# A change to a kernel

A Trainium2 kernel in Tile for eight cores. Each change is traced through the code before it is run; then its result is given, and at the end why.

## The inputs

From the reference program:

~~~python
kernel_name = 'mk_prb_d1_jaxref_r8_2b400a'
_drawn_inputs = setup_float32
def setup_float32(seed: int=0):
    np.random.seed(seed)
    _w = jnp.asarray
    def _L0_attn_setup():
        import jax, jax.numpy as jnp
        import numpy as np
        B, S, D, H, F = (4, 1024, 128, 16, 64)
        DK = D // H
        EPS = 1e-06
        def _heads(x, W, b):
            y = jnp.einsum('bsd,de->bse', x, W) + b
            return y.reshape(x.shape[0], x.shape[1], H, DK).transpose(0, 2, 1, 3)
        key = jax.random.key(0)
        ks = jax.random.split(key, 6)
        scale = 1.0 / np.sqrt(D)
        x = jax.random.normal(ks[0], (B, S, D), dtype=jnp.float32)
        Wq = jax.random.normal(ks[1], (D, D), dtype=jnp.float32) * scale
        Wk = jax.random.normal(ks[2], (D, D), dtype=jnp.float32) * scale
        Wv = jax.random.normal(ks[3], (D, D), dtype=jnp.float32) * scale
        Wo = jax.random.normal(ks[4], (D, D), dtype=jnp.float32) * scale
        rw = jax.random.normal(ks[5], (H, DK, F), dtype=jnp.float32) / np.sqrt(DK)
        zb = jnp.zeros((D,), dtype=jnp.float32)
        return {'x': x, 'Wq': Wq, 'bq': zb, 'Wk': Wk, 'bk': zb, 'Wv': Wv, 'bv': zb, 'Wo': Wo, 'bo': zb, 'rw': rw}
    _L0_attn_in = _L0_attn_setup()
    def _L0_ffn_setup():
        import jax, jax.numpy as jnp
        import numpy as np
        E, H, I = (8, 128, 512)
        B, S = (4, 256)
        key = jax.random.key(0)
        k0, k1, k2, k3 = jax.random.split(key, 4)
        s = 0.02
        return {'hidden_states': jax.random.normal(k0, (B, S, H), dtype=jnp.float32), 'w1': jax.random.normal(k1, (E, H, I), dtype=jnp.float32) * s, 'b1': jnp.zeros((E, I), dtype=jnp.float32), 'w2': jax.random.normal(k2, (E, I, H), dtype=jnp.float32) * s, 'b2': jnp.zeros((E, H), dtype=jnp.float32), 'wr': jax.random.normal(k3, (H, E), dtype=jnp.float32) * s, 'br': jnp.zeros((E,), dtype=jnp.float32)}
    _L0_ffn_in = _L0_ffn_setup()
    _d = {'L0_attn_x': _L0_attn_in['x'], 'L0_attn_Wq': _L0_attn_in['Wq'], 'L0_attn_bq': _L0_attn_in['bq'], 'L0_attn_Wk': _L0_attn_in['Wk'], 'L0_attn_bk': _L0_attn_in['bk'], 'L0_attn_Wv': _L0_attn_in['Wv'], 'L0_attn_bv': _L0_attn_in['bv'], 'L0_attn_Wo': _L0_attn_in['Wo'], 'L0_attn_bo': _L0_attn_in['bo'], 'L0_attn_rw': _L0_attn_in['rw'], 'L0_ffn_w1': _L0_ffn_in['w1'], 'L0_ffn_b1': _L0_ffn_in['b1'], 'L0_ffn_w2': _L0_ffn_in['w2'], 'L0_ffn_b2': _L0_ffn_in['b2'], 'L0_ffn_wr': _L0_ffn_in['wr'], 'L0_ffn_br': _L0_ffn_in['br']}
    _x0 = _d['L0_attn_x']
    _d['L0_attn_x'] = jax.random.normal(jax.random.fold_in(jax.random.key(0), 1), (16, 256, 128), dtype=_x0.dtype)
    del _x0
    return _d
def setup_float32(seed=0):
    import zlib
    import numpy as np
    out = dict(_drawn_inputs(seed))
    spreads = {'L0_attn_bq': (0.0, 0.8),
     'L0_attn_bk': (0.0, 0.8),
     'L0_attn_bv': (0.0, 0.1),
     'L0_attn_bo': (0.0, 0.1),
     'L0_ffn_b1': (0.0, 0.636),
     'L0_ffn_b2': (0.0, 0.1),
     'L0_ffn_br': (0.0, 0.1)}
    factors = {}
    for name, (base, spread) in spreads.items():
        noise = np.random.default_rng([zlib.crc32(name.encode()), seed]).standard_normal(out[name].shape)
        drawn = base * np.exp(spread * noise) if base else spread * noise
        out[name] = jnp.asarray(drawn.astype(out[name].dtype))
    for name, factor in factors.items():
        out[name] = (out[name] * factor).astype(out[name].dtype)
    return out
def setup_inputs():
    return {k: jnp.asarray(v).astype(jnp.bfloat16) for k, v in setup_float32(0).items()}
~~~

## The kernel

This version passes the check below.

~~~python
import concourse.bass as bass
import concourse.tile as tile
from concourse import mybir
from concourse.libnrt import ArmIdentity, get_dma_mask_from_physical
F32 = mybir.dt.float32
F16 = mybir.dt.float16
BF = mybir.dt.bfloat16
I32 = mybir.dt.int32
U16 = mybir.dt.uint16
ACTF = mybir.ActivationFunctionType
OP = mybir.AluOpType
AX = mybir.AxisListType
PE, ACT, DVE = mybir.EngineType.PE, mybir.EngineType.Activation, mybir.EngineType.DVE
POOL, SP = mybir.EngineType.Pool, mybir.EngineType.SP
EPS = 1e-6
def input_shard_spec():
    return {"L0_attn_x": (("core_a", "core_b", "hbm"), None, None)}
def kernel(tc, ins, outs):
    nc = tc.nc
    x = ins["L0_attn_x"]
    out = outs[0]
    phys_of = {ArmIdentity(k, n=128).logical: ArmIdentity(k, n=128).pa for k in range(128)}
    with (
        tc.tile_pool(name="w", bufs=1) as wp,
        tc.tile_pool(name="ps", bufs=8, space=bass.MemoryType.PSUM) as pp,
    ):
        def sb(shape, dt, name):
            return wp.tile(shape, dt, name=name)
        def mm(shape=(128, 512), dt=F32, name="mm"):
            return pp.tile(list(shape), dt, name=name, tag="mm")
        order = tc.manual_schedule(engines={PE, ACT, DVE, POOL, SP})
        order.__enter__()
        xs = sb([128, 4, 128], BF, "xs")
        wr = sb([128, 8], BF, "wr")
        rwl = sb([128, 64], BF, "rwl")
        brb = sb([128, 8], BF, "brb")
        bqk = sb([128, 2], BF, "bqk")
        bvb = sb([128, 128], BF, "bvb")
        b1p = sb([128, 512], BF, "b1p")
        b2z = sb([128, 4, 128], BF, "b2z")
        MT = sb([128, 128], BF, "MT")
        ones = sb([128, 128], BF, "ones")
        epst = sb([128, 1], F32, "epst")
        dum = sb([128, 2], F32, "dum")
        nc.vector.memset(epst[:], 1e-5)
        nc.scalar.activation(out=dum[:, 0:1], in_=epst[:], func=ACTF.Sqrt)
        nc.vector.memset(ones[:], 1.0)
        nc.vector.memset(b1p[:], 0.0)
        nc.vector.memset(b2z[:], 0.0)
        MG = sb([128, 128], BF, "MG")
        nc.gpsimd.memset(MG[:], 0.0)
        nc.gpsimd.memset(MG[:, 32:33], 1.0)
        w1 = sb([128, 8, 512], BF, "w1")
        w2 = sb([128, 8, 512], BF, "w2")
        W = {k: sb([128, 128], BF, k) for k in ("Wk", "Wq", "Wv", "Wo")}
        def ldw(k):
            nc.sync.dma_start(out=W[k][:], in_=ins["L0_attn_" + k][:, :])
        nc.sync.dma_start(out=xs[:].rearrange("p (b j) d -> p b (j d)", b=2), in_=x.rearrange("b (p j) d -> p b (j d)", p=128))
        def bcast(k, n):
            return ins[k].rearrange("(o d) -> o d", o=1).to_broadcast([128, n])
        def up_w(a, b):
            nc.sync.dma_start(out=w1[:, a:b, :], in_=ins["L0_ffn_w1"][a:b].rearrange("e k i -> k e i"))
        with nc.allow_non_contiguous_dma(reason="bias columns"):
            nc.sync.dma_start(out=wr[:], in_=ins["L0_ffn_wr"][:, :])
            nc.sync.dma_start(out=brb[:], in_=bcast("L0_ffn_br", 8))
            ldw("Wk")
            up_w(0, 2)
            nc.sync.dma_start(out=rwl[:], in_=ins["L0_attn_rw"].rearrange("h k f -> (h k) f"))
            nc.sync.dma_start(out=bqk[:, 1:2], in_=ins["L0_attn_bk"].rearrange("(p o) -> p o", o=1))
            ldw("Wq")
            nc.sync.dma_start(out=bqk[:, 0:1], in_=ins["L0_attn_bq"].rearrange("(p o) -> p o", o=1))
        up_w(2, 4)
        ldw("Wv")
        nc.sync.dma_start(out=b1p[0:8, :], in_=ins["L0_ffn_b1"][:, :])
        up_w(4, 6)
        nc.sync.dma_start(out=b1p[32:40, :], in_=ins["L0_ffn_b1"][:, :])
        nc.sync.dma_start(out=bvb[:], in_=bcast("L0_attn_bv", 128))
        up_w(6, 8)
        ldw("Wo")
        for g in range(2):
            nc.sync.dma_start(out=w2[:, g * 4:g * 4 + 4, :].rearrange("p e (c d) -> p e c d", c=4), in_=ins["L0_ffn_w2"][g * 4:g * 4 + 4].rearrange("e (p c) d -> p e c d", p=128))
        for c in range(4):
            nc.sync.dma_start(out=b2z[8 * c:8 * c + 8, c, :], in_=ins["L0_ffn_b2"][:, :])
        nc.sync.dma_start(out=b2z[32:33, :, :], in_=ins["L0_attn_bo"].rearrange("(o c d) -> o c d", o=1, c=1).to_broadcast([1, 4, 128]))
        w1v = w1[:].rearrange("k e (p c) -> k e c p", c=4)
        w2v = w2[:].rearrange("p e (c d) -> p e c d", c=4)
        b1v = b1p[:].rearrange("k (p c) -> k c p", c=4)
        ltp = sb([128, 4, 128], BF, "ltp")
        nc.vector.memset(ltp[:], 0.0)
        mean = sb([128, 128], BF, "mean")
        nc.vector.memset(mean[:], 1.0 / 128)
        epsm = sb([128, 128], BF, "epsm")
        nc.vector.memset(epsm[:], EPS)
        vaug = sb([128, 4, 16, 9], BF, "vaug")
        nc.vector.memset(vaug[:].rearrange("p c h d -> p (c h) d")[:, :, 8:9], 1.0)
        ident = sb([128, 128], BF, "ident")
        nc.gpsimd.memset(ident[:], 1.0)
        nc.gpsimd.affine_select(out=ident[:], in_=ident[:], pattern=[[-1, 128]], compare_op=OP.is_equal, fill=0.0, base=0, channel_multiplier=1)
        ec = sb([128, 2, 8], F32, "ec")
        nc.gpsimd.iota(ec[:], pattern=[[1, 2], [1, 8]], base=0, channel_multiplier=0, allow_small_or_imprecise_dtypes=True)
        tri = sb([128, 128], BF, "tri")
        nc.gpsimd.memset(tri[:], 1.0)
        nc.gpsimd.affine_select(out=tri[:], in_=tri[:], pattern=[[1, 128]], compare_op=OP.is_gt, fill=0.0, base=0, channel_multiplier=-1)
        hm = sb([128, 16], BF, "hm")
        nc.gpsimd.memset(hm[:], 1.0)
        nc.gpsimd.affine_select(out=hm[:], in_=hm[:], pattern=[[-8, 16]], compare_op=OP.is_ge, fill=0.0, base=0, channel_multiplier=1)
        nc.gpsimd.affine_select(out=hm[:], in_=hm[:], pattern=[[8, 16]], compare_op=OP.is_ge, fill=0.0, base=7, channel_multiplier=-1)
        m2 = sb([128, 2], F32, "m2")
        nc.gpsimd.memset(m2[:], 1.0)
        nc.gpsimd.affine_select(out=m2[:, 0:1], in_=m2[:, 0:1], pattern=[[0, 1]], compare_op=OP.is_gt, fill=0.0, base=64, channel_multiplier=-1)
        nc.gpsimd.affine_select(out=m2[:, 1:2], in_=m2[:, 1:2], pattern=[[0, 1]], compare_op=OP.is_ge, fill=0.0, base=-64, channel_multiplier=1)
        sgn = sb([128, 1], F32, "sgn")
        nc.gpsimd.memset(sgn[:], 1.0)
        nc.gpsimd.affine_select(out=sgn[:], in_=sgn[:], pattern=[[0, 1]], compare_op=OP.is_ge, fill=-1.0, base=31, channel_multiplier=-1)
        cst = sb([128, 2, 8], BF, "cst")
        nc.gpsimd.memset(cst[:], 4.0)
        nc.gpsimd.memset(cst[:, 0, 0:7], 0.0)
        neg = sb([128, 128], BF, "neg")
        nc.gpsimd.memset(neg[:], -1.0)
        sd = sb([1, 2, 3], F32, "sd")
        nc.gpsimd.memset(sd[:, 0, :], 1.0)
        nc.gpsimd.memset(sd[:, 1, :], -1.0)
        vals = sb([1, 22], I32, "vals")
        vf = sb([1, 22], F32, "vf")
        nc.gpsimd.memset(vf[:, 20:21], 1.0)
        nc.gpsimd.memset(vf[:, 21:22], -1.0)
        iot = sb([128, 512], F16, "iot")
        nc.gpsimd.iota(iot[:], pattern=[[1, 512]], base=0, channel_multiplier=0, allow_small_or_imprecise_dtypes=True)
        h4 = sb([128, 4], BF, "h4")
        nc.gpsimd.tensor_tensor(out=h4[:], in0=hm[:, 0:4], in1=hm[:, 4:8], op=OP.add)
        junk = mm()
        def warm(n):
            for _ in range(n):
                nc.tensor.matmul(junk[:, 0:128], lhsT=ones[:], rhs=ones[:], start=True, stop=True)
        warm(18)
        xTp = [mm((128, 256), BF) for _ in range(2)]
        xT = sb([128, 512], BF, "xT")
        for b in range(2):
            for c in range(2):
                nc.tensor.transpose(xTp[b][:, c * 128:(c + 1) * 128], xs[:, 2 * b + c, :], ident[:])
            nc.scalar.activation(out=xT[:, b * 256:(b + 1) * 256], in_=xTp[b][:], func=ACTF.Copy)
        lp = mm((128, 8))
        nc.tensor.matmul(lp[:], lhsT=ones[:], rhs=wr[:], start=True, stop=True)
        lq = mm((128, 4, 8))
        warm(7)
        st = sb([128, 4, 6], F32, "st")
        mv = sb([128, 4, 2], F32, "mv")
        for c in range(4):
            nc.vector.bn_stats(out=st[:, c, :], in_=xs[:, c, :])
        for c in range(4):
            nc.vector.bn_aggr(out=mv[:, c, :], in_=st[:, c, :])
        mw = sb([128, 4, 8], F32, "mw")
        nc.vector.tensor_tensor(out=mw[:], in0=mv[:, :, 0:1].to_broadcast([128, 4, 8]), in1=lp[:].unsqueeze(1).to_broadcast([128, 4, 8]), op=OP.mult)
        sg = sb([128, 4], F32, "sg")
        L = sb([128, 4, 8], F32, "L")
        rstd = sb([128, 4], F32, "rstd")
        nmr = sb([128, 4], F32, "nmr")
        nc.scalar.activation(out=sg[:], in_=mv[:, :, 1], func=ACTF.Sqrt, bias=epst[:, 0:1])
        nc.scalar.activation(out=dum[:, 1:2], in_=epst[:], func=ACTF.Gelu)
        for c in range(4):
            nc.tensor.matmul(lq[:, c, :], lhsT=xT[:, c * 128:(c + 1) * 128], rhs=wr[:], start=True, stop=True)
        nc.vector.tensor_tensor(out=mw[:], in0=lq[:], in1=mw[:], op=OP.subtract)
        nc.vector.tensor_tensor(out=L[:], in0=brb[:].unsqueeze(1).to_broadcast([128, 4, 8]), in1=sg[:].unsqueeze(2).to_broadcast([128, 4, 8]), op=OP.mult)
        nc.vector.reciprocal(out=rstd[:], in_=sg[:])
        xnTp = mm(dt=BF)
        m8 = sb([128, 4, 8], F32, "m8")
        ix = sb([128, 4, 8], U16, "ix")
        M = sb([128, 4, 8], BF, "M")
        nc.vector.tensor_tensor(out=L[:], in0=L[:], in1=mw[:], op=OP.add)
        nc.vector.scalar_tensor_tensor(out=nmr[:], in0=mv[:, :, 0], scalar=-1.0, in1=rstd[:], op0=OP.mult, op1=OP.mult)
        xn = sb([128, 4, 128], BF, "xn")
        for c in (2, 3):
            nc.gpsimd.tensor_scalar(out=xn[:, c, :], in0=xs[:, c, :], scalar1=rstd[:, c:c + 1], scalar2=nmr[:, c:c + 1], op0=OP.mult, op1=OP.add)
        nc.scalar.activation(out=xn[:, 1, :], in_=xs[:, 1, :], func=ACTF.Identity, bias=nmr[:, 1:2], scale=rstd[:, 1:2])
        warm(8)
        warm(3)
        nc.gpsimd.tensor_tensor(out=h4[:], in0=h4[:], in1=hm[:, 8:12], op=OP.add)
        nc.gpsimd.tensor_tensor(out=h4[:], in0=h4[:], in1=hm[:, 12:16], op=OP.add)
        BD = sb([128, 4, 64], BF, "BD")
        nc.gpsimd.tensor_tensor(out=BD[:], in0=rwl[:].unsqueeze(1).to_broadcast([128, 4, 64]), in1=h4[:].unsqueeze(2).to_broadcast([128, 4, 64]), op=OP.mult)
        bd = BD[:].rearrange("p h f -> p (h f)")
        for c in range(4):
            nc.vector.max(out=m8[:, c, :], in_=L[:, c, :])
        for c in range(4):
            nc.vector.max_index(out=ix[:, c, :], in_max=m8[:, c, :], in_values=L[:, c, :])
        nc.vector.tensor_scalar(out=xn[:, 0, :], in0=xs[:, 0, :], scalar1=rstd[:, 0:1], scalar2=nmr[:, 0:1], op0=OP.mult, op1=OP.add)
        nc.vector.tensor_tensor(out=ltp[:].rearrange("p c (a e) -> p c a e", a=4)[:, :, 0:2, 0:8], in0=ix[:, :, 0:1].unsqueeze(3).to_broadcast([128, 4, 2, 8]), in1=ec[:].unsqueeze(1).to_broadcast([128, 4, 2, 8]), op=OP.is_lt)
        nc.vector.tensor_tensor(out=M[:], in0=ix[:, :, 0:1].to_broadcast([128, 4, 8]), in1=ec[:, 0, :].unsqueeze(1).to_broadcast([128, 4, 8]), op=OP.is_equal)
        xnT = sb([128, 512], BF, "xnT")
        g = sb([128, 4], F32, "g")
        nc.vector.tensor_tensor(out=g[:], in0=m8[:, :, 0], in1=m8[:, :, 1], op=OP.subtract)
        nc.vector.tensor_tensor(out=g[:], in0=g[:], in1=rstd[:], op=OP.mult)
        qT = sb([128, 512], BF, "qT")
        kT = sb([128, 512], BF, "kT")
        kp = sb([128, 4, 1024], BF, "kp")
        qp = sb([128, 8, 512], BF, "qp")
        kvb = sb([128, 2, 8, 2, 9], BF, "kvb")
        att = sb([128, 4, 16, 8], BF, "att")
        va = vaug[:].rearrange("p c h d -> p c (h d)")
        def proj(t, wn, i):
            p = mm()
            nc.tensor.matmul(p[:], lhsT=W[wn][:], rhs=xnT[:], start=True, stop=True)
            nc.scalar.activation(out=t[:], in_=p[:], func=ACTF.Identity, bias=bqk[:, i:i + 1])
        def vproj():
            p = mm()
            for c in range(4):
                nc.tensor.matmul(p[:, c * 128:(c + 1) * 128], lhsT=xnT[:, c * 128:(c + 1) * 128], rhs=W["Wv"][:], start=True, stop=True)
            return lambda: nc.vector.tensor_tensor(out=vaug[:, :, :, 0:8], in0=p[:].rearrange("p (c h d) -> p c h d", c=4, d=8), in1=bvb[:].rearrange("p (h d) -> p h d", d=8).unsqueeze(1).to_broadcast([128, 4, 16, 8]), op=OP.add)
        def relu(o, i, act, eps):
            if act:
                nc.scalar.activation(out=o, in_=i, func=ACTF.Relu)
            else:
                nc.vector.tensor_scalar(out=o, in0=i, scalar1=0.0, scalar2=EPS if eps else None, op0=OP.max, op1=OP.add if eps else OP.bypass)
        def kfeat(b, on):
            ps = [mm((128, 2, 256)) for _ in range(4)]
            for c in range(2):
                for r in range(4):
                    t = (2 * b + c) * 128
                    nc.tensor.matmul(ps[r][:, c, :], lhsT=kT[32 * r:32 * r + 32, t:t + 128], rhs=bd[32 * r:32 * r + 32, :], start=True, stop=True, skip_group_check=True)
            assert on in ("dada", "adad")
            kplain.append(on.index("a"))
            return [lambda r=r: relu(kp[:, 2 * b:2 * b + 2, r * 256:(r + 1) * 256], ps[r][:], on[r] == "a", True) for r in range(4)]
        kplain = []
        def qfeat(k, on):
            ps = [mm() for _ in range(4)]
            for r in range(4):
                nc.tensor.matmul(ps[r][:], lhsT=bd[32 * r:32 * r + 32, k * 128:(k + 1) * 128], rhs=qT[32 * r:32 * r + 32, :], start=True, stop=True)
            assert on == "dada"
            return [lambda r=r: relu(qp[:, 2 * r + k, :], ps[r][:], on[r] == "a", True) for r in range(4)]
        def run(fs):
            for f in fs:
                f()
        def kvmat(b):
            kvp = mm((128, 144))
            r = kplain[b]
            for c in (2 * b, 2 * b + 1):
                nc.tensor.matmul(kvp[:].rearrange("p (r d) -> p r d", d=36)[:, r::2, :], lhsT=epsm[:], rhs=va[:, c, :].rearrange("p (r d) -> p r d", d=36)[:, r::2, :], start=(c == 2 * b), stop=False, skip_group_check=True)
            for c in (2 * b, 2 * b + 1):
                for j in range(8):
                    nc.tensor.matmul(kvp[:, j * 18:(j + 1) * 18], lhsT=kp[:, c, j * 128:(j + 1) * 128], rhs=va[:, c, j * 18:(j + 1) * 18], start=False, stop=(j == 7 and c == 2 * b + 1), skip_group_check=True)
            nc.vector.tensor_tensor(out=kvb[:, b], in0=kvp[:].rearrange("p (j t d) -> p j t d", t=2, d=9), in1=m2[:].unsqueeze(1).unsqueeze(3).to_broadcast([128, 8, 2, 9]), op=OP.mult)
        def qkv(b):
            kb = kvb[:, b].rearrange("p j t d -> p (j t d)")
            op_ = mm((128, 2, 144))
            kp4, op4 = kb.rearrange("p (r k d) -> p r k d", k=2, d=18), op_[:].rearrange("p c (r k d) -> p c r k d", k=2, d=18)
            for cc in range(2):
                if cc == 0:
                    nc.tensor.matmul(op4[:, :, 1::2].rearrange("p c r k d -> p c r (k d)"), lhsT=epsm[:], rhs=kp4[:, 1::2].rearrange("p r k d -> p r (k d)").unsqueeze(1).to_broadcast([128, 2, 2, 36]), start=True, stop=False, skip_group_check=True)
                c = 2 * b + cc
                for j in range(8):
                    nc.tensor.matmul(op_[:, cc, j * 18:(j + 1) * 18], lhsT=qp[:, j, c * 128:(c + 1) * 128], rhs=kb[:, j * 18:(j + 1) * 18], start=False, stop=True, skip_group_check=True)
            o4 = op_[:].rearrange("p c (h d) -> p c h d", d=9)
            nc.tensor.matmul(o4[:, :, :, 8], lhsT=epsm[:], rhs=mean[:, 0:32].rearrange("p (c h) -> p c h", c=2), start=False, stop=True, skip_group_check=True)
            rn = sb([128, 2, 16], F32, f"rn{b}")
            return [
                lambda: nc.vector.reciprocal(out=rn[:], in_=o4[:, :, :, 8]),
                lambda: nc.vector.tensor_tensor(out=att[:, 2 * b:2 * b + 2], in0=o4[:, :, :, 0:8], in1=rn[:].unsqueeze(3).to_broadcast([128, 2, 16, 8]), op=OP.mult),
            ]
        def xtr(*cs):
            for c in cs:
                nc.tensor.transpose(xnTp[:, c * 128:(c + 1) * 128], xn[:, c, :], ident[:])
        xtr(2, 0, 3)
        q = mm((128, 64))
        qv = q[:, 0:32].rearrange("p (c e) -> p c e", e=8)
        for c in range(4):
            nc.tensor.matmul(qv, lhsT=ones[:, 0:128], rhs=ltp[:, c, 0:8].unsqueeze(1).to_broadcast([128, 4, 8]), start=(c == 0), stop=False, skip_group_check=True)
        for c in range(3):
            nc.tensor.matmul(qv[:, c + 1:4, :], lhsT=ones[:, 0:128], rhs=M[:, c, :].unsqueeze(1).to_broadcast([128, 3 - c, 8]), start=False, stop=False, skip_group_check=True)
        nc.tensor.matmul(qv, lhsT=tri[:], rhs=M[:], start=False, stop=True, skip_group_check=True)
        xtr(1)
        nc.scalar.activation(out=xnT[:], in_=xnTp[:], func=ACTF.Copy)
        nc.scalar.activation(out=g[:], in_=g[:], func=ACTF.Tanh, scale=0.5)
        tqt = mm((128, 28))
        tq = tqt[:, 0:16].rearrange("p (a b) -> p a b", a=2)
        nc.tensor.matmul(tq, lhsT=ones[:], rhs=cst[:], start=True, stop=False, skip_group_check=True)
        for c in range(4):
            nc.tensor.matmul(tq[:, 0, 0:7], lhsT=ones[:], rhs=ltp[:, c, 1:8], start=False, stop=False, skip_group_check=True)
            nc.tensor.matmul(tq[:, 1, 0:7], lhsT=neg[:], rhs=ltp[:, c, 7:0:-1], start=False, stop=(c == 3), skip_group_check=True)
            nc.tensor.matmul(tqt[:, 16:17], lhsT=ltp[:, c, :], rhs=ones[:, 0:1], start=False, stop=(c == 3), skip_group_check=True)
        mq = sb([128, 4, 8], F32, "mq")
        nc.vector.tensor_tensor(out=mq[:], in0=qv, in1=M[:], op=OP.mult)
        pos = sb([128, 4], F32, "pos")
        nc.vector.tensor_reduce(out=pos[:], in_=mq[:], axis=AX.X, op=OP.add)
        P = sb([128, 4, 512], BF, "P")
        T = sb([1, 2, 8], F32, "T")
        ends = sb([1, 2], I32, "ends")
        z = sb([1, 2, 8], F32, "z")
        zt = sb([1, 2, 8], F32, "zt")
        thr = sb([128, 1], F32, "thr")
        inn, outr = T[:, :, 0:3], T[:, :, 1:4]
        some = sb([1, 2, 3], F32, "some")
        om = sb([1, 2, 3], F32, "om")
        two = sb([1, 2, 3], F32, "two")
        df = sb([1, 2, 3], F32, "df")
        ti = sb([1, 2, 3], F32, "ti")
        vv = lambda k: vf[:, 6 * k:6 * k + 6].rearrange("o (a b) -> o a b", a=2)
        def slots(c):
            nc.vector.tensor_scalar(out=P[:, c, :], in0=iot[:], scalar1=pos[:, c:c + 1], scalar2=None, op0=OP.is_equal)
        nc.vector.tensor_copy(out=T[:], in_=tq[0:1])
        nc.vector.tensor_copy(out=thr[:], in_=tqt[:, 16:17])
        slots(0)
        nc.vector.tensor_tensor(out=some[:], in0=outr, in1=inn, op=OP.is_gt)
        nc.vector.scalar_tensor_tensor(out=df[:], in0=inn, scalar=2.0, in1=outr, op0=OP.mult, op1=OP.subtract)
        slots(1)
        nc.vector.scalar_tensor_tensor(out=two[:], in0=df[:], scalar=0.0, in1=some[:], op0=OP.is_ge, op1=OP.mult)
        nc.gpsimd.tensor_scalar(out=z[:], in0=T[:], scalar1=0.0, scalar2=None, op0=OP.is_equal)
        nc.gpsimd.tensor_tensor(out=vv(2), in0=inn, in1=sd[:], op=OP.mult)
        nc.gpsimd.tensor_scalar(out=om[:], in0=outr, scalar1=1.0, scalar2=None, op0=OP.max)
        nc.scalar.activation(out=zt[:], in_=z[:], func=ACTF.Copy, scale=1000.0)
        nc.gpsimd.tensor_tensor(out=zt[:], in0=zt[:], in1=T[:], op=OP.add)
        nc.gpsimd.tensor_tensor(out=ti[:], in0=two[:], in1=inn, op=OP.mult)
        nc.gpsimd.tensor_scalar(out=vv(1), in0=two[:], scalar1=1.0, scalar2=None, op0=OP.add)
        nc.gpsimd.tensor_tensor(out=vv(0), in0=om[:], in1=ti[:], op=OP.subtract)
        slots(2)
        nc.vector.tensor_reduce(out=vf[:, 18:20], in_=zt[:], axis=AX.X, op=OP.min)
        slots(3)
        with nc.allow_low_precision(reason="a count of at most 7"):
            nc.vector.tensor_reduce(out=ends[:], in_=z[:], axis=AX.X, op=OP.add)
        nc.gpsimd.tensor_copy(out=vals[:], in_=vf[:])
        oh = sb([128, 512], BF, "oh")
        nc.vector.tensor_scalar(out=oh[:], in0=iot[:], scalar1=thr[:, 0:1], scalar2=sgn[:, 0:1], op0=OP.is_ge, op1=OP.mult)
        xsp = [mm((128, 256)) for _ in range(2)]
        xsT = sb([128, 512], BF, "xsT")
        def scatter(c):
            for s in range(2):
                nc.tensor.matmul(xsp[s][:], lhsT=xn[:, c, :], rhs=P[:, c, s * 256:(s + 1) * 256], start=(c == 0), stop=(c == 3))
        warm(4)
        proj(kT, "Wk", 1)
        scatter(0)
        proj(qT, "Wq", 0)
        scatter(1)
        vadd = vproj()
        scatter(2)
        scatter(3)
        kf = kfeat(0, "adad")
        PG = sb([128, 4, 512], BF, "PG")
        PT = sb([128, 16, 128], BF, "PT")
        def gated(eng, c):
            if eng is nc.scalar:
                eng.activation(out=PG[:, c, :], in_=P[:, c, :], func=ACTF.Copy, scale=g[:, c:c + 1])
            else:
                eng.tensor_scalar(out=PG[:, c, :], in0=P[:, c, :], scalar1=g[:, c:c + 1], scalar2=None, op0=OP.mult)
            nc.sync.dma_start_transpose(out=PT[:, 4 * c:4 * c + 4, :], in_=PG[:, c, :])
        nc.vector.tensor_copy(out=xsT[:, 0:256], in_=xsp[0][:])
        nc.vector.tensor_scalar(out=g[:], in0=g[:], scalar1=0.5, scalar2=0.5, op0=OP.mult, op1=OP.add)
        gated(nc.vector, 3)
        nc.scalar.activation(out=xsT[:, 256:512], in_=xsp[1][:], func=ACTF.Copy)
        run(kf)
        vadd()
        gated(nc.scalar, 2)
        why = "clamped to the window by the max and min above"
        _, fe = nc.values_load_multi_w_load_instructions(ends[0:1, 0:2], engines=[POOL], min_val=0, max_val=7, skip_runtime_bounds_check_because=why)
        wf1 = sb([128, 2, 512], BF, "wf1")
        wf2 = sb([128, 2, 512], BF, "wf2")
        for s in range(2):
            nc.gpsimd.tensor_copy(out=wf1[:, s, :], in_=w1[:, bass.ds(fe[s] if s == 0 else 7 - fe[s], 1), :].squeeze(1))
        wf1v = wf1[:].rearrange("k e (p c) -> k e c p", c=4)
        wf2v = wf2[:].rearrange("p e (c d) -> p e c d", c=4)
        for c in range(2):
            gated(nc.gpsimd, c)
        for s in range(2):
            nc.gpsimd.tensor_copy(out=wf2[:, s, :], in_=w2[:, bass.ds(fe[s] if s == 0 else 7 - fe[s], 1), :].squeeze(1))
        gath = sb([128, 8, 512], BF, "gath")
        nc.gpsimd.tensor_copy(out=gath[:, 0, 0:2], in_=PT[:, 11:16:4, 0])
        nc.gpsimd.memset(gath[:, 0, 0:2], 0.0)
        regs = [nc.tensor.shape_register(i) for i in range(8)]
        passes = [(3, 2, 0), (2, 1, 0), (1, 0, 0), (4, 5, 1), (5, 4, 1), (6, 3, 1), ("f", 6, 0), ("f", 7, 1)]
        def windows():
            _, nv = nc.values_load_multi_w_load_instructions(vals[0:1, :], engines=[PE], min_val=-512, max_val=512, skip_runtime_bounds_check_because=why)
            one, mone = nv[20], nv[21]
            d = lambda i: [(mone if i // 3 else one, nv[i]), (nv[12 + i], nv[6 + i]), (one, one), (one, one)]
            f = lambda i: [(mone if i else one, nv[18 + i]), (one, one), (one, one), (one, one)]
            nc.tensor.move_shape(regs[0:4], [d(i) for i in range(4)])
            nc.tensor.move_shape(regs[4:8], [d(4), d(5), f(0), f(1)])
        windows()
        def win(a, i, side):
            return (a[:, ::-1] if side else a).shape_from_register(regs[i])
        h = sb([128, 4, 512], BF, "h")
        def up(c):
            p = mm()
            for (e, i, side) in passes:
                lw = wf1v[:, side, c, :] if e == "f" else w1v[:, e, c, :]
                nc.tensor.matmul(win(p[:], i, side), lhsT=lw, rhs=win(xsT[:], i, side), start=True, stop=False, skip_group_check=True)
                nc.tensor.matmul(win(p[:], i, side), lhsT=b1v[:, c, :], rhs=win(oh[:], i, side), start=False, stop=True, skip_group_check=True)
            return lambda: nc.scalar.activation(out=h[:, c, :], in_=p[:], func=ACTF.Gelu)
        gl = up(0)
        kf = kfeat(1, "dada")
        gl()
        run(kf)
        nc.vector.tensor_tensor(out=MG[:, 0:32].rearrange("p (c e) -> p c e", c=4), in0=M[:], in1=g[:].unsqueeze(2).to_broadcast([128, 4, 8]), op=OP.mult)
        gl = up(1)
        gl()
        kvmat(0)
        run(qfeat(0, "dada"))
        mt = mm((128, 128), BF)
        nc.tensor.transpose(mt[:], MG[:], ident[:])
        nc.vector.tensor_copy(out=MT[:], in_=mt[:])
        gl = up(2)
        gl()
        run(qfeat(1, "dada"))
        gl = up(3)
        gl()
        kvmat(1)
        n0 = qkv(0)
        run(n0)
        yp = mm()
        attT = sb([128, 512], BF, "attT")
        for (e, i, side) in passes:
            for c in range(4):
                lw = wf2v[:, side, c, :] if e == "f" else w2v[:, e, c, :]
                nc.tensor.matmul(win(yp[:], i, side), lhsT=lw, rhs=win(h[:, c, :], i, side), start=(c == 0), stop=(c == 3), skip_group_check=True)
        yT = sb([128, 512], BF, "yT")
        for s in range(2):
            nc.scalar.activation(out=yT[:, s * 256:(s + 1) * 256], in_=yp[:, s * 256:(s + 1) * 256], func=ACTF.Copy)
        acc = [None] * 4
        def atr(b):
            p = mm((128, 256), BF)
            for k in range(2):
                nc.tensor.transpose(p[:, k * 128:(k + 1) * 128], att[:, 2 * b + k].rearrange("p h d -> p (h d)"), ident[:])
            return lambda: nc.vector.tensor_copy(out=attT[:, b * 256:(b + 1) * 256], in_=p[:])
        def ytr(k):
            nc.tensor.matmul(ysp[k][:], lhsT=yT[:, k * 128:(k + 1) * 128], rhs=ident[:], start=True, stop=True)
        def bias2(c, first):
            nc.tensor.matmul(acc[c][:], lhsT=MT[:], rhs=b2z[:, c, :], start=first, stop=False)
        def addx(c):
            nc.tensor.matmul(acc[c][:], lhsT=ident[:], rhs=xs[:, c, :], start=False, stop=False)
        def wo(c, first, last):
            nc.tensor.matmul(acc[c][:], lhsT=attT[:, c * 128:(c + 1) * 128], rhs=W["Wo"][:], start=first, stop=last)
        def unperm(k, c, last):
            nc.tensor.matmul(acc[c][:], lhsT=PT[:, c * 4 + k, :], rhs=ys[:, k, :], start=False, stop=last and k == 3)
        def finish(b):
            nc.vector.tensor_tensor(out=fin[b][:, 0, :], in0=acc[2 * b][:], in1=xs[:, 2 * b, :], op=OP.add)
            nc.scalar.activation(out=fin[b][:, 1, :], in_=acc[2 * b + 1][:], func=ACTF.Copy)
        ys = sb([128, 4, 128], BF, "ys")
        fin = [sb([128, 2, 128], BF, f"fin{b}") for b in range(2)]
        cp0 = atr(0)
        cp0()
        n1 = qkv(1)
        ysp = [mm((128, 128)) for _ in range(4)]
        for c in (0, 1):
            acc[c] = mm((128, 128))
        ytr(0)
        ytr(1)
        wo(0, True, False)
        wo(1, True, False)
        ytr(2)
        ytr(3)
        for k in (0, 2):
            nc.scalar.activation(out=ys[:, k, :], in_=ysp[k][:], func=ACTF.Copy)
        n1[0]()
        for k in (1, 3):
            nc.vector.tensor_copy(out=ys[:, k, :], in_=ysp[k][:])
        n1[1]()
        bias2(0, False)
        bias2(1, False)
        addx(1)
        for k in range(4):
            unperm(k, 0, True)
            unperm(k, 1, True)
        f2 = [f[:].rearrange("p c d -> p (c d)") for f in fin]
        ov = out.rearrange("(r b) (p j) d -> p r b (j d)", b=2, p=128)
        finish(0)
        nc.scalar.dma_start(out=ov[:, 0, 0], in_=f2[0])
        for c in (3, 2):
            acc[c] = mm((128, 128))
            bias2(c, True)
        addx(3)
        cp1 = atr(1)
        cp1()
        for k in range(4):
            unperm(k, 3, False)
        for k in range(4):
            unperm(k, 2, False)
        wo(2, False, True)
        wo(3, False, True)
        finish(1)
        nc.scalar.dma_start(out=ov[:, 0, 1], in_=f2[1])
        order.__exit__(None, None, None)
        with tc.collective(replica_groups=[list(range(8))], shared_outs=[gath[:]], sems=4) as cc:
            for arm in tc.SwitchCoreId([POOL, SP], n=128):
                r = arm.logical % 8
                dst = phys_of[arm.logical - r]
                def lanes(k):
                    return get_dma_mask_from_physical(phys_of[arm.logical - r + k].phys, dst.phys)
                if r:
                    for b in range(2):
                        cc.remote_dma(gath[:, r, b * 256:(b + 1) * 256], f2[b], remote_sem=cc.sems[r // 4 * 2 + b], pid=dst.pnc, routing_id=dst.rid, dma_engine_mask=lanes(r))
                else:
                    cc.wait_entry_barrier(synchronizes=[gath[:]])
                    for b in range(2):
                        for half in range(2):
                            k0, k1 = max(1, 4 * half), 4 * half + 4
                            got = gath[:, k0:k1, b * 256:(b + 1) * 256]
                            cc.wait_inc(cc.sems[2 * half + b], sum(bin(lanes(k)).count("1") for k in range(k0, k1)), acquire=[got])
                            nc.sync.dma_start(out=ov[:, k0:k1, b], in_=got)
~~~

## The check

Each version is built for the chip and then run in the instruction-level simulator with its race detector on. The run must end, and the outputs must be finite and agree with the reference within bounds. A version can fail by a data race, a semaphore race, a deadlock, NaN or inf, wrong values, a read of memory that it has not written, or a refusal by the build. The simulator fills memory that was never written with NaN and refuses most reads of bytes that still belong to an earlier tile. Tile gives a tile its slot at its first write; tiles of one tag take their slots in the order in which the code first writes them, while other ready work may be reordered; a deadlock over slots is found when the kernel is built. The race detector takes semaphore waits and drains, with what follows from them, as order. Queue order serves between TensorE's matmuls and transposes, except in the row-tile case below; on another engine it does not order a compute instruction's write after an earlier compute instruction's read, whatever the distance. It also counts as data races, when nothing orders them, two engines on one PSUM bank and 32-partition quadrant, reads included; two matmuls from different row tiles of one tiling mode into one bank and quadrant; and two Pool instructions in which different Q7 cores both read or both write the same 16 partitions, the cores being counted from each operand's start partition. A wait on an engine's compute instruction covers its earlier compute instructions. Most reads of SBUF or PSUM bytes last written under another tensor's name are refused, padding included.

## Change 1, to the kernel above

~~~diff
--- before.py
+++ after.py
@@ -204,8 +204,11 @@
         def vproj():
             p = mm()
             for c in range(4):
-                nc.tensor.matmul(p[:, c * 128:(c + 1) * 128], lhsT=xnT[:, c * 128:(c + 1) * 128], rhs=W["Wv"][:], start=True, stop=True)
-            return lambda: nc.vector.tensor_tensor(out=vaug[:, :, :, 0:8], in0=p[:].rearrange("p (c h d) -> p c h d", c=4, d=8), in1=bvb[:].rearrange("p (h d) -> p h d", d=8).unsqueeze(1).to_broadcast([128, 4, 16, 8]), op=OP.add)
+                nc.tensor.matmul(p[:, c * 128:(c + 1) * 128], lhsT=xnT[:, c * 128:(c + 1) * 128], rhs=W["Wv"][:], start=(c == 0), stop=False, skip_group_check=True)
+            def fill():
+                nc.tensor.matmul(p[:].rearrange("p (c f) -> p c f", c=4), lhsT=mean[:], rhs=bvb[:].unsqueeze(1).to_broadcast([128, 4, 128]), start=False, stop=True, skip_group_check=True)
+                return lambda: nc.scalar.activation(out=vaug[:, :, :, 0:8], in_=p[:].rearrange("p (c h d) -> p c h d", c=4, d=8), func=ACTF.Copy)
+            return fill
         def relu(o, i, act, eps):
             if act:
                 nc.scalar.activation(out=o, in_=i, func=ACTF.Relu)
@@ -333,6 +336,7 @@
         scatter(2)
         scatter(3)
         kf = kfeat(0, "adad")
+        vcopy = vadd()
         PG = sb([128, 4, 512], BF, "PG")
         PT = sb([128, 16, 128], BF, "PT")
         def gated(eng, c):
@@ -346,8 +350,7 @@
         gated(nc.vector, 3)
         nc.scalar.activation(out=xsT[:, 256:512], in_=xsp[1][:], func=ACTF.Copy)
         run(kf)
-        vadd()
-        gated(nc.scalar, 2)
+        vcopy()
         why = "clamped to the window by the max and min above"
         _, fe = nc.values_load_multi_w_load_instructions(ends[0:1, 0:2], engines=[POOL], min_val=0, max_val=7, skip_runtime_bounds_check_because=why)
         wf1 = sb([128, 2, 512], BF, "wf1")
@@ -360,9 +363,6 @@
             gated(nc.gpsimd, c)
         for s in range(2):
             nc.gpsimd.tensor_copy(out=wf2[:, s, :], in_=w2[:, bass.ds(fe[s] if s == 0 else 7 - fe[s], 1), :].squeeze(1))
-        gath = sb([128, 8, 512], BF, "gath")
-        nc.gpsimd.tensor_copy(out=gath[:, 0, 0:2], in_=PT[:, 11:16:4, 0])
-        nc.gpsimd.memset(gath[:, 0, 0:2], 0.0)
         regs = [nc.tensor.shape_register(i) for i in range(8)]
         passes = [(3, 2, 0), (2, 1, 0), (1, 0, 0), (4, 5, 1), (5, 4, 1), (6, 3, 1), ("f", 6, 0), ("f", 7, 1)]
         def windows():
@@ -387,6 +387,7 @@
         kf = kfeat(1, "dada")
         gl()
         run(kf)
+        gated(nc.vector, 2)
         nc.vector.tensor_tensor(out=MG[:, 0:32].rearrange("p (c e) -> p c e", c=4), in0=M[:], in1=g[:].unsqueeze(2).to_broadcast([128, 4, 8]), op=OP.mult)
         gl = up(1)
         gl()
@@ -395,6 +396,9 @@
         mt = mm((128, 128), BF)
         nc.tensor.transpose(mt[:], MG[:], ident[:])
         nc.vector.tensor_copy(out=MT[:], in_=mt[:])
+        gath = sb([128, 8, 512], BF, "gath")
+        nc.gpsimd.tensor_copy(out=gath[:, 0, 0:2], in_=PT[:, 11:16:4, 0])
+        nc.gpsimd.memset(gath[:, 0, 0:2], 0.0)
         gl = up(2)
         gl()
         run(qfeat(1, "dada"))
@@ -460,7 +464,7 @@
         f2 = [f[:].rearrange("p c d -> p (c d)") for f in fin]
         ov = out.rearrange("(r b) (p j) d -> p r b (j d)", b=2, p=128)
         finish(0)
-        nc.scalar.dma_start(out=ov[:, 0, 0], in_=f2[0])
+        nc.sync.dma_start(out=ov[:, 0, 0], in_=f2[0])
         for c in (3, 2):
             acc[c] = mm((128, 128))
             bias2(c, True)
@@ -474,7 +478,7 @@
         wo(2, False, True)
         wo(3, False, True)
         finish(1)
-        nc.scalar.dma_start(out=ov[:, 0, 1], in_=f2[1])
+        nc.sync.dma_start(out=ov[:, 0, 1], in_=f2[1])
         order.__exit__(None, None, None)
         with tc.collective(replica_groups=[list(range(8))], shared_outs=[gath[:]], sems=4) as cc:
             for arm in tc.SwitchCoreId([POOL, SP], n=128):
~~~

### Trace

1. The hunks in order.
 - `vproj`: the four matmuls into `p` (tag "mm") change from `start=True` to `start=(c == 0), stop=False`. A new `fill()` adds one matmul of `mean` by `bvb`, and the evacuation to `vaug` moves from a DVE add to an ACT Copy.
 - `vcopy = vadd()` is inserted after `kfeat(0, "adad")`.
 - `vadd()` becomes `vcopy()`, and `gated(nc.scalar, 2)` is removed.
 - The three `gath` lines leave their place after the `wf2` copies.
 - `gated(nc.vector, 2)` enters after the second `run(kf)`, touching `PG[:, 2]` and `PT[:, 8:12]`.
 - The `gath` lines return after the `MT` copy.
 - Two output DMAs move from the ACT queue to the SP queue.

2. Written bits of `p`. Do the matmuls c=1..3, now without start, add onto stale data? `p` is [128,512] fp32, which is 2 KiB and one bank. The c=0 matmul writes 128 output partitions, so all four quadrants. The Trainium skill's PSUM page states that a first matmul clears the bits of the whole bank over the quadrants written. After c=0 the bits are set on columns 0..127 only. c=1 on 128..255 finds clear bits and overwrites; c=2 likewise; c=3 on 384..511 likewise. Then `fill` has `start=False` over 512 columns whose bits are all set, so it adds everywhere. No stale element is reached.

3. Value of the fill. Output row m, column (c,f) gets the sum over k of `mean[k,m] * bvb[k,f]`. `mean` is memset to 1/128, a power of two and so exact in bf16. `bvb` is filled on all 128 partitions by `bcast("L0_attn_bv", 128)`, so every k holds the same bv[f]. The sum is 128 · bv[f]/128 = bv[f], up to fp32 rounding. The four c groups each receive it through the step-0 dimension: out view [128,4,128], rhs [128,4,128], 512 columns, one bank. This equals the removed DVE add.

4. Closures. `vadd = vproj()` now holds `fill`; `vcopy = vadd()` emits the matmul and holds the lambda; `vcopy()` emits the ACT copy. Is the copy emitted before the fill anywhere? The fill precedes `PG`, and the copy follows `run(kf)`. The copy reads `p`, last written by the fill, so Tile's tracked dependency gives it a wait on PE. It reads PSUM in fp32 and writes bf16 to SBUF at 2-byte-aligned addresses with 9-element steps, which ScalarE may do. The constant column 8 of `vaug` has its own DVE memset and is not covered by `0:8`. `kvmat` reads `vaug` much later on PE with tracked dependencies on both writers.

5. Row tiles. Between `vproj` and the fill, PE runs `kfeat(0)`, whose four row tiles each write their own `ps[r]`. Does the fill meet a different row tile in its bank? `vproj` and the fill both use all 128 rows, and `p` is still live, so no `ps[r]` shares its bank.

6. Slots. The tag has 8. At the fill the possible holders are kT's p, qT's p, xsp0, xsp1, the v tile and four `ps`, nine in all. kT's p is freed by an ACT activation emitted before, whose inputs do not depend on the later tiles. `up(0)` takes the next tile and `kfeat(1)` four more. The waits they may need are on the evacuation of qT's p, the `xsT` copies, the `kf` relus and `vcopy`, all emitted earlier on DVE and ACT. `vcopy` waits on the fill, which comes before `up(0)` on PE. Does the fill wait on something later? It needs `bvb`, an initial load on SP ahead of every transpose, and `mean`, an early memset. No cycle forms.

7. `gated(nc.vector, 2)`. It reads `P[:, 2]`, written by `slots(2)`, and `g`, already rescaled by 0.5 and 0.5 on DVE before `gated(nc.vector, 3)`. It writes `PG[:, 2]`, and nothing else writes that chunk now. ACT's Copy with scale g and DVE's mult by g compute the same product. The SP transposes now run in the order 3, 0, 1, 2, all on one queue, so no second transposing stream appears. The last waits on DVE, which waits on `kf(1)` from PE; PE up to there needs `xsT`, `oh`, `vals` and `wf1`, and nothing from PT. `PT[:, 8:12]` is first consumed in `unperm` for c=2, long after.

8. The moved probe. `gath[:, 0, 0:2]` is copied from `PT[:, 11:16:4, 0]`, indices 11 and 15, chunks 2 and 3. At its old place chunk 2 would be unwritten, since `gated(2)` now comes later. Does the new place come after that call? It follows the `MT` copy, which follows `gated(nc.vector, 2)`, so both chunks are written and the DMA waits are tracked. On Pool nothing lies between the `wf2` copies and this copy, so no Pool work is newly held behind it. The memset after it rewrites the same elements on the same engine, a pair whose neighbours are unchanged. `gath` is a single-buffer tile with its own name, so its space total does not change.

9. Remote traffic against transposes. The sends need `fin`. `fin[0]` needs PT chunks 0 and 1, and `fin[1]` needs 2 and 3, through `unperm`. The first write of `gath` now waits for the transposes of chunk 2, issued last on SP, and of chunk 3. That gate is later than before, not earlier. The printed check names no fault for that overlap.

10. Output DMAs on SP. `f2[0]` joins `fin[0]` chunk 0 from DVE and chunk 1 from ACT. On the ACT queue the chunk 1 write also needed a wait; on SP both writers are other engines and both are tracked. SP holds these behind the four transposes, whose `PG` inputs are all written ahead of `fin`, so SP is not blocked by them. The targets `ov[:, 0, 0]` and `ov[:, 0, 1]` are disjoint from `ov[:, k0:k1, b]` with k0 ≥ 1. The remote DMAs only read `fin`, and `fin` has no later writer.

11. Lost waits. ACT no longer reads `P` or `g` in the gated product, and DVE no longer writes `vaug[..., 0:8]`. ACT's first `vaug` write touches bytes no earlier ACT instruction reads, so no unordered write after a read arises there.

12. Weighing. No fault was met. The riskiest new access is the fill's accumulation onto `p` across the bank, closed by `start=(c == 0)` clearing the whole bank once and by `bvb` filling all 128 partitions. Next is the moved probe's read of chunk 2, closed by its place after `gated(nc.vector, 2)`. The forecast is a pass.

Verdict before the run: it passes the check (chance of passing: 89 in 100).

### Result

The version passed the check.

## Why change 1 passed

A near version read memory that it had not written, or went out of bounds:

~~~text
concourse.bass_interp.WorkerFailure: Worker process crashed during simulation: 1 (exit code 1), 2 (exit code 1), 3 (exit code 1), 4 (exit code 1), 5 (exit code 1), 6 (exit code 1), 7 (exit code 1), 8 (exit code 1)
Worker 1 raised RuntimeError: Attempt to read data for sbuf tensor PT_412 (id: 79) accessed memory that's partially uninitialized
(The other workers' errors are in this exception's `raised`, and on stderr.)
~~~

From that version to this one:

~~~diff
--- before.py
+++ after.py
@@ -364,7 +364,4 @@
         for s in range(2):
             nc.gpsimd.tensor_copy(out=wf2[:, s, :], in_=w2[:, bass.ds(fe[s] if s == 0 else 7 - fe[s], 1), :].squeeze(1))
-        gath = sb([128, 8, 512], BF, "gath")
-        nc.gpsimd.tensor_copy(out=gath[:, 0, 0:2], in_=PT[:, 11:16:4, 0])
-        nc.gpsimd.memset(gath[:, 0, 0:2], 0.0)
         regs = [nc.tensor.shape_register(i) for i in range(8)]
         passes = [(3, 2, 0), (2, 1, 0), (1, 0, 0), (4, 5, 1), (5, 4, 1), (6, 3, 1), ("f", 6, 0), ("f", 7, 1)]
@@ -400,4 +397,7 @@
         nc.tensor.transpose(mt[:], MG[:], ident[:])
         nc.vector.tensor_copy(out=MT[:], in_=mt[:])
+        gath = sb([128, 8, 512], BF, "gath")
+        nc.gpsimd.tensor_copy(out=gath[:, 0, 0:2], in_=PT[:, 11:16:4, 0])
+        nc.gpsimd.memset(gath[:, 0, 0:2], 0.0)
         gl = up(2)
         gl()
~~~

The place that could most easily have broken is the Pool probe `nc.gpsimd.tensor_copy(out=gath[:, 0, 0:2], in_=PT[:, 11:16:4, 0])`. It reads indices 11 and 15 of `PT`. `gated` fills `PT[:, 4 * c:4 * c + 4, :]`, so index 11 belongs to chunk 2 (8 to 11) and index 15 to chunk 3 (12 to 15).

The change removes `gated(nc.scalar, 2)` and puts `gated(nc.vector, 2)` after the second `run(kf)`. Without a manual dependency or a run-time loop, a dependency on a write exists only if the write stands earlier in the code. The passing version places the probe after the copy into `MT`, which follows `gated(nc.vector, 2)`, so Tile makes the copy wait for both transposes.

The near version differs only in that the three `gath` lines stood after the `wf2` copies. There chunk 3 had its transpose before it, while chunk 2's came later in the code. The message says that a read of `PT_412` met memory "that's partially uninitialized". It does not name the instruction, but this copy is the only read of `PT` in the lines that differ, and there index 15 was written and index 11 not. The rule is the check's refusal of unwritten memory.

The new bias matmul holds because `start=(c == 0)` clears the bank's bits once, the four projections set all 512 columns, and `fill` then adds 128 · `bvb`/128.

The trace in hindsight. One sentence is false: step 7 ends by saying that `PT[:, 8:12]` is first consumed in `unperm` for c=2, but the probe reads index 11, which lies in chunk 2, well before that. Step 8 puts this right without saying so, and the verdict does not suffer. Step 8 decided the case: it worked out indices 11 and 15, noted that at the old place chunk 2 would be unwritten, and found the new place after `gated(nc.vector, 2)`. The near run's message fits that.

Step 12 ranked the bias fill as the riskiest access and the probe second; the near run shows the probe was the place that could fail. The pass settles steps 2, 3 and 6 for the simulator: the values agree, and the build found no deadlock over the slots.

Step 9 leaves one doubt open. A simulator pass is no proof of what transposes beside remote writes do on the chip (not run).

To carry over. When a change moves the call that fills one chunk of a tile later in the code, list every earlier read of that tile, strided probes included, work out which chunk each index falls in, and check that the read still stands after that chunk's write.
